# A change to a kernel

A Trainium2 kernel in Tile. Each change is traced through the code before it is run; then its result is given, and at the end why.

## The inputs

From the reference program:

~~~python
kernel_name = 'mk_gnn_resnorm_d1_gnn_r8_2b60a8'
~~~

The reference program's inputs, by name, type and shape:

~~~text
x: float32 [1250, 512]
src: int32 [40000]
dst: int32 [40000]
edge_attr_3: float32 [40000, 3]
edge_weight: float32 [40000]
L0_gnn_W1: float32 [128, 128]
L0_gnn_b1: float32 [128]
L0_gnn_W2: float32 [20, 384]
L0_gnn_b2: float32 [384]
L0_gnn_W3: float32 [128, 384]
L0_gnn_b3: float32 [384]
L0_gnn_U: float32 [128, 128]
L0_gnn_V: float32 [128, 128]
L0_gnn_Wu1: float32 [256, 128]
L0_gnn_bu1: float32 [128]
L0_gnn_Wu2: float32 [128, 384]
L0_gnn_bu2: float32 [384]
~~~

## The kernel

This version passes the check below. Parts that the changes do not touch are left out, as marked.

~~~python
import math
from contextlib import ExitStack
import numpy as np
import concourse.bass as bass
import concourse.tile as tile
from concourse import mybir
from concourse._compat import with_exitstack
F32 = mybir.dt.float32
F16 = mybir.dt.float16
BF16 = mybir.dt.bfloat16
F32R = mybir.dt.float32r
I32 = mybir.dt.int32
# ... lines 13 to 16 left out
P = 128
C = 128
# ... lines 19 to 27 left out
CHUNK = 512
TPC = CHUNK // P
CPG = 4
SHARE = 16
MARGIN = 8
WIN = SHARE + 2 * MARGIN
GSPAN = CPG * SHARE
REACH = GSPAN - SHARE + WIN
KEPT = P - 2 * MARGIN
LOW = 256
PARTS = 5
PACK = 4096.0
REC = 8
GROUP = 4
# ... lines 42 to 69 left out
):
    nc = tc.nc
    n_nodes, width = x.shape
    n_edges = src.shape[0]
    NB = -(-n_nodes // P)
    tail = n_nodes - (NB - 1) * P
    NCH = -(-n_edges // CHUNK)
    NGR = -(-NCH // CPG)
    NCP = NGR * CPG
    sh = Shared()
    sh.x, sh.src, sh.dst, sh.edge_attr, sh.edge_weight, sh.out = (
        x, src, dst, edge_attr, edge_weight, out,
    )
    sh.n_nodes, sh.width, sh.n_edges, sh.NB, sh.tail = n_nodes, width, n_edges, NB, tail
    sh.NCH, sh.NGR, sh.NCP = NCH, NGR, NCP
    const = ctx.enter_context(tc.tile_pool(name="const", bufs=1))
    fields = ctx.enter_context(tc.tile_pool(name="fields", bufs=1))
    sh.counts = fields.tile([P, NB, NGR * GSPAN + REACH - GSPAN], F16, name="counts")
    edges = sh.counts.rearrange("s a n -> s (a n)")[:NCP, : 10 * CHUNK].bitcast(F32)
    sh.att_r, sh.src_r, sh.wgt_r = (
        edges[:, a * CHUNK : (a + n) * CHUNK] for a, n in ((0, 3), (3, 1), (4, 1))
    )
    front_scope = ctx.enter_context(ExitStack())
    front = front_scope.enter_context(tc.tile_pool(name="front", bufs=1))
# ... lines 94 to 96 left out
    rest = n_edges - full * CHUNK
    def load_edges(t, ap, per=1):
# ... lines 99 to 101 left out
        if rest:
            nc.sync.dma_start(
                t[full : full + 1, : rest * per], flat[n:].rearrange("(o e) -> o e", o=1)
# ... lines 105 to 107 left out
    def numbers(shape, pattern, base, step, name):
        t = const.tile(shape, F32, name=name)
        nc.gpsimd.iota(
            t, pattern=pattern, base=base, channel_multiplier=step,
# ... lines 112 to 115 left out
    assert all(0 <= inside - (SHARE * c - MARGIN) < WIN for c in range(full, NCP))
# ... lines 117 to 119 left out
    sh.store = const.tile([P, NB * width * 3 // 2], F32, name="store")
    sh.xt = sh.store[:, : NB * width].rearrange("p (b f) -> p b f", f=width)
    last = n_nodes + MARGIN - (NB - 1) * P
    warm = const.tile([P, 1], F32, name="warm")
    nc.vector.memset(warm, 0.0)
    nc.vector.memset(sh.xt[last // 32 * 32 :, NB - 1, :], 0.0)
# ... lines 126 to 131 left out
    load_all_nodes(nc.scalar, slice(V, width))
    nc.scalar.activation(warm, warm, AF.Silu)
    diff = front.tile([P, P], I32)
    nc.gpsimd.iota(diff, pattern=[[1, P]], base=0, channel_multiplier=-1)
    nc.gpsimd.memset(sh.src_r[unfilled:, :], 0.0)
    nc.gpsimd.memset(sh.wgt_r[unfilled:, :], 1.0)
    part = numbers([P, 1], [[0, 1]], 0, 1, "part")
    lane = numbers([P, P], [[1, P]], 0, 0, "lane")
    half_n = numbers([P, N_RBF], [[1, N_RBF]], 1, 0, "half_n")
    load_all_nodes(nc.gpsimd, slice(0, V))
# ... lines 142 to 145 left out
    room = sh.store[:, NB * width :]
    sh.w1_sb, sh.w3_sb, sh.b3_sb = room[:C, :C], room[:C, C : C + V], room[0:1, C + V : C + 2 * V]
    sh.h_t = room[:C, C + 2 * V : C + 2 * V + NB * P]
    nc.sync.dma_start(sh.w1_sb, w1)
    sh.b1_sb = load(nc.sync, b1.rearrange("(p o) -> p o", o=1), [C, 1], "b1_sb")
    first_last = slice(0, 3, 2)
    bias_f = front.tile([BIAS_ROWS, V + 2 * C], F32, name="bias_f")
    nc.vector.memset(bias_f, 0.0)
    for row in range(0, BIAS_ROWS, 32):
        to = bias_f[row : row + 1, :]
        nc.sync.dma_start(to[:, :V], b3.rearrange("(o f) -> o f", o=1))
        nc.sync.dma_start(
            to[:, V:].rearrange("o (h c) -> o h c", c=C),
# ... lines 159 to 170 left out
    sh.w2_sb = w2_sb
    sh.u_sb = load(nc.gpsimd, u, [C, C], "u_sb")
    sh.v_sb = load(nc.gpsimd, v, [C, C], "v_sb")
    sh.wu1_sb = load(nc.gpsimd, wu1.rearrange("(h p) f -> p h f", p=C), [C, 2, C], "wu1_sb")
    sh.bu1_sb = load(nc.gpsimd, bu1.rearrange("(p o) -> p o", o=1), [C, 1], "bu1_sb")
    sh.wu2_sb = load(
        nc.gpsimd, wu2.rearrange("p (h c) -> p h c", c=C)[:, first_last, :], [C, 2, C], "wu2_sb"
    )
    sh.b3, sh.bu2 = b3, bu2
# ... lines 180 to 182 left out
    nc.vector.tensor_scalar(
        share, part[:NCP, :], float(SHARE), float(-MARGIN), op0=ALU.mult, op1=ALU.add
# ... lines 185 to 187 left out
    sh.ones_r = const.tile([BIAS_ROWS, P], BF16, name="ones_r")
    nc.vector.tensor_copy(sh.ones_r, ones[:BIAS_ROWS, :])
    nc.vector.tensor_scalar(half_n, half_n, 0.5, None, op0=ALU.mult)
    sh.ones, sh.ident, sh.lane, sh.part, sh.half_n = ones, ident, lane, part, half_n
    row_i = front.tile([P, 1], I32)
    nc.vector.tensor_copy(row_i, part)
    nc.vector.tensor_scalar(row_i, row_i, -WIN, None, op0=ALU.bitwise_and)
    place = front.tile([P, 3], F32)
    nc.vector.tensor_copy(place[:, 2:3], row_i)
    nc.vector.scalar_tensor_tensor(
        place[:, 0:1], place[:, 2:3], float(SHARE - WIN) / WIN, part, op0=ALU.mult, op1=ALU.add
# ... lines 199 to 205 left out
    sh.sel = const.tile([P, 2, P], F32, name="sel")
# ... lines 207 to 210 left out
    ends = front.tile([NCP, 2], F32)
    nc.vector.tensor_reduce(ends[:, 0:1], local_r, AX.X, ALU.min)
    nc.vector.tensor_reduce(ends[:, 1:2], local_r, AX.X, ALU.max)
    misses = front.tile([NCP, 1], F32)
    nc.vector.tensor_scalar(ends[:, 1:2], ends[:, 1:2], float(WIN - 1), None, op0=ALU.is_gt)
    nc.vector.scalar_tensor_tensor(
        misses, ends[:, 0:1], 0.0, ends[:, 1:2], op0=ALU.is_lt, op1=ALU.max
# ... lines 218 to 222 left out
    sh.local = fields.tile([P, NGR, TPC * CPG], F32, name="local")
    sh.weight = fields.tile([P, NGR, TPC * CPG], F32, name="weight")
    sh.attr = fields.tile([P, NGR, TPC * CPG, 3], F32, name="attr")
    sh.src_i = fields.tile([P, NGR, TPC * CPG], I32, name="src_i")
    sh.src_f = fields.tile([P, NGR, TPC * CPG], F32, name="src_f")
    def by_tile(ps, t, col, per, to):
# ... lines 229 to 232 left out
        nc.scalar.copy(
            to.rearrange("p g (i j) -> p i g j", i=TPC),
            tp[:, :, :NCP].rearrange("p i (g j) -> p i g j", j=CPG),
        )
    s_ts = []
    def turn_s(b0, n):
# ... lines 239 to 243 left out
        s_ts.append(s_t)
# ... lines 245 to 250 left out
    sh.by_tile = by_tile
# ... lines 252 to 257 left out
    for s_t, span in zip(s_ts[1:], spans[1:]):
        inner_layer(s_t, *span)
    sh.bias = const.tile([BIAS_ROWS, V + 2 * C], BF16, name="bias")
# ... lines 261 to 264 left out
    low_row = slice(BIAS_ROWS - 1, BIAS_ROWS)
    nc.vector.tensor_sub(sh.bias[low_row, :], bias_f[low_row, :], sh.bias[low_row, :])
    sh.table1 = tc.dram_tile([NB * P, V + 2 * C], F32, name="table1")
    sh.table2 = tc.dram_tile([NB * P, width], F32, name="table2")
# ... lines 269 to 277 left out
def by_sixteen(n):
    whole = n // 16 * 16
    return [(first, end) for first, end in ((0, whole), (whole, n)) if end > first]
def load_nodes(engine, sh, to, first, end, cols, at=0):
    low, high, node = places(sh, first)
    if end > first + 1:
        n = P * (end - first)
        engine.dma_start(
            to[:, first - at : end - at, cols],
# ... lines 287 to 289 left out
    for i, j in by_sixteen(high - low):
        engine.dma_start(to[low + i : low + j, first - at, cols], sh.x[node + i : node + j, cols])
# ... lines 292 to 321 left out
def second_table(tc, sh):
    nc = tc.nc
    NB, width, x1, ident = sh.NB, sh.width, sh.x1, sh.ident
    with tc.tile_pool(name="upd1", bufs=1) as one, tc.tile_pool(
        name="upd2", bufs=1
    ) as two, tc.tile_pool(name="ps_upd", bufs=1, space=PSUM) as ps_upd:
# ... lines 328 to 331 left out
        for b in range(NB):
# ... lines 333 to 350 left out
            for i in range(3):
                nc.tensor.matmul(vv_p[:, i, :], vu_t[:, i, :], sh.v_sb, start=True, stop=True)
# ... lines 353 to 360 left out
        for b in range(NB):
# ... lines 362 to 377 left out
            row = two.tile([P, width], F32)
# ... lines 379 to 406 left out
def first_table(tc, sh):
    nc = tc.nc
    NB = sh.NB
    with tc.tile_pool(name="node1", bufs=1) as one, tc.tile_pool(
        name="node2", bufs=2
    ) as two, tc.tile_pool(name="ps_node", bufs=2, space=PSUM) as ps_node:
        s_t = one.tile([C, NB * P], F32)
        h_t = one.tile([C, NB * P], F32)
        for b0 in range(0, NB, 4):
            n = min(4, NB - b0)
            cols = slice(b0 * P, (b0 + n) * P)
# ... lines 418 to 437 left out
def windowed(tc, sh):
    nc = tc.nc
    NB, NGR, NCH, width = sh.NB, sh.NGR, sh.NCH, sh.width
    lane, ident = sh.lane, sh.ident
    last_rows = sh.n_edges - (NCH - 1) * CHUNK
    NP = NB * P
    BANK = 512
    EPG = TPC * CPG
    ROWS = 4
    assert NP == PARTS * LOW and P == 2 * GSPAN and WIN == 2 * SHARE and NGR == 2 * NB
    assert LOW == 2 * P and PARTS * REACH <= BANK and sh.n_nodes + MARGIN <= NP
    def lanes(g, i, j):
        c = g * CPG + j
        if c >= NCH:
            return 0
        n = CHUNK if c < NCH - 1 else last_rows
        return max(0, min(P, n - i * P))
    batches = [(g, i) for g in range(NGR) for i in range(TPC) if lanes(g, i, 0)]
    NT = len(batches)
    def tiles(g, i):
        return [j for j in range(CPG) if lanes(g, i, j)]
    def runs(g, i):
        out = []
        for j in tiles(g, i):
            if out and lanes(g, i, out[-1][-1]) == lanes(g, i, j):
                out[-1].append(j)
            else:
                out.append([j])
        return [(slice(js[0], js[-1] + 1), len(js), lanes(g, i, js[0])) for js in out]
    def group_rows(g):
        return max(j + 1 for j in range(CPG) if lanes(g, 0, j)) * WIN
# ... lines 469 to 475 stand in the diff
        if k < 2:
            return sh.xt[:, b, k * width // 2 : (k + 1) * width // 2].bitcast(BF16)
        at = NB * width + b * width // 2
        return sh.store[:, at : at + width // 2].bitcast(BF16)
    with tc.tile_pool(name="msg", bufs=4) as pool, tc.tile_pool(
        name="rbf", bufs=1
    ) as rbf, tc.manual_schedule(), ExitStack() as banks:
        number = pool.tile([P, LOW], F16, name="number", bufs=1)
        nc.gpsimd.iota(
            number, pattern=[[1, LOW]], base=0, channel_multiplier=0,
            allow_small_or_imprecise_dtypes=True,
        )
        turn = pool.tile([P, 2, N_RBF, EPG], F32, name="turn", bufs=1)
        NE = NGR * EPG
        every = sh.weight.rearrange("p g t -> p (g t)")
        inv = pool.tile([P, V], F32, name="vv", bufs=1)[:, :NE]
        ratio = pool.tile([P, NE], F32, name="ratio", bufs=1)
# ... lines 493 to 500 left out
        part = pool.tile([P, V], F32, name="square", bufs=1)[:, :NE]
# ... lines 502 to 507 left out
        def fades(part):
            if part == 0:
# ... lines 510 to 514 left out
        def floors(to, size):
            nc.vector.tensor_scalar(
                to, src_f, 1.0 / size, -0.5 + 0.5 / size, op0=ALU.mult, op1=ALU.add
            )
            nc.vector.tensor_scalar(to, to, MAGIC, MAGIC, op0=ALU.add, op1=ALU.subtract)
        def split_sources(step):
            if step == 0:
                floors(part, LOW)
                nc.vector.scalar_tensor_tensor(
                    column, part[:, :, None].to_broadcast([P, NE, 2]), float(WIN),
# ... lines 525 to 532 left out
            nc.vector.scalar_tensor_tensor(
                worth, part, -2.0, worth, op0=ALU.mult, op1=ALU.add
# ... lines 535 to 539 left out
        sums = {1: pool.tile([P, width], F32, name="sums_1", bufs=2)}
        nc.gpsimd.memset(sums[1][P - WIN :, :], 0.0)
        def work():
            return ps_work.tile([P, BANK], F32, name="work")
        rows_of, msgs, onehots, turned, hots, spread = {}, {}, {}, {}, {}, {}
        aggs, adjs, ebs, pairs = {}, {}, {}, {}
        sync = mybir.DependencyInfo(mybir.DependencyClass.Sync, mybir.DependencyReason.DATA)
        def gather(t, behind=None):
            g, i = batches[t]
            rows_t = pool.tile([P, CPG, V + 2 * C], F32, name="rows_t", bufs=ROWS)
            for j in tiles(g, i):
                n = lanes(g, i, j)
                got = nc.gpsimd.indirect_dma_start(
# ... lines 553 to 555 left out
                    in_offset=bass.IndirectOffsetOnAxis(
                        ap=sh.src_i[:n, g, i * CPG + j : i * CPG + j + 1], axis=0
                    ),
                )
                if behind is not None and j == 0:
                    tc.add_manual_dep(
                        got.ins, behind.ins.name, sync,
                        reason="so that rows come while PE is ahead of DVE",
                    )
            rows_of[t] = rows_t
        def make_turns(g, n, part):
            shape = [P, n, N_RBF, EPG]
            args = turn[:, :n].rearrange("p g n t -> p (g n t)")
            if part == 0:
                share = ratio[:, g * EPG : (g + n) * EPG].rearrange("p (g t) -> p g t", t=EPG)
# ... lines 571 to 574 left out
            elif part == 1:
                wholes[g] = rbf.tile([P, 2 * N_RBF * EPG], F32, name="whole")[:, : n * N_RBF * EPG]
# ... lines 577 to 579 left out
            elif part == 2:
                nc.vector.tensor_sub(args, args, wholes.pop(g))
            elif part == 3:
                nc.scalar.activation(args, args, AF.Sin, scale=TWO_PI)
        wholes = {}
        basis = pool.tile([P, EPG, FEAT], F32, name="basis", bufs=1)
        nc.gpsimd.memset(basis[:, :, N_RBF:], 0.0)
        nc.gpsimd.memset(basis[:, :, N_RBF], 1.0)
        def make_basis(g):
            nc.vector.tensor_mul(
                basis[:, :, :N_RBF],
                turn[:, (g + 1) % 2 if g else 0].rearrange("p n t -> p t n"),
                fade[:, g * EPG : (g + 1) * EPG, None].to_broadcast([P, EPG, N_RBF]),
            )
        def turn_basis(g):
            tp = work()
            for i in range(TPC):
                nc.tensor.transpose(
                    tp[:, i * P : (i + 1) * P],
                    basis[:, i * CPG : (i + 1) * CPG, :].rearrange("p t f -> p (t f)"), ident,
                )
            turned[g] = pool.tile([P, TPC, P], F32, name="basis_t", bufs=2)
            nc.scalar.copy(turned[g].rearrange("p i e -> p (i e)"), tp)
        def make_hot(g):
            hot = pool.tile([P, EPG, WIN], F32, name="hot", bufs=2)
            nc.vector.tensor_tensor(
                hot,
                lane[:, None, :WIN].to_broadcast([P, EPG, WIN]),
                sh.local[:, g, :, None].to_broadcast([P, EPG, WIN]),
# ... lines 609 to 621 stand in the diff
        def distances(t):
            g, i = batches[t]
            onehots[t] = pool.tile([P, CPG, P], F16, name="one", bufs=3)
            for j in tiles(g, i):
                e = g * EPG + i * CPG + j
                nc.scalar.activation(
                    onehots[t][:, j, :], number[:, :P], AF.Abs, bias=low[:, e : e + 1]
                )
        def mark_sources(t):
            g, i = batches[t]
            for j in tiles(g, i):
                e = g * EPG + i * CPG + j
                one = onehots[t][:, j, :]
                nc.scalar.activation(
                    one, one, AF.Relu, scale=less[:, e : e + 1], bias=worth[:, e : e + 1]
                )
        def edge_factors(t):
            g, i = batches[t]
            eb = ps_work.tile([P, CPG, BANK], F32, name="eb")
            for j in tiles(g, i):
                rows = slice(j * FEAT, j * FEAT + N_RBF + 1)
                made = nc.tensor.matmul(
                    eb[:, j, :V], turned[g][rows, i, :], sh.w2_sb[rows, :],
                    start=True, stop=True,
                )
            ebs[t] = eb
            return made
        def messages(t):
# ... lines 650 to 657 stand in the diff
                    eb[:m, js, None, :C].to_broadcast([m, n, 3, C]),
                )
            msgs[t] = msg
        def make_pair(t):
            g, i = batches[t]
            pair = pool.tile([P, CPG, PARTS * WIN], F16, name="pair", bufs=2)
            for js, n, m in runs(g, i):
                e = g * EPG + i * CPG + js.start
                shape = [m, n, PARTS * WIN // 2, 2]
                nc.vector.tensor_tensor(
                    pair[:m, js, :].rearrange("p t (l h) -> p t l h", h=2),
                    number[:m, : PARTS * WIN].rearrange("p (l h) -> p l h", h=2)[
                        :, None
                    ].to_broadcast(shape),
                    column[:m, e : e + n, None, :].to_broadcast(shape),
                    op=ALU.is_equal,
                )
            pairs[t] = pair
        def add_messages(t):
            g, i = batches[t]
            if i == 0:
                aggs[g] = ps_sum.tile([P, width], F32, name="agg")
            agg, msg, js = aggs[g], msgs.pop(t), tiles(g, i)
            for j in js:
                m = lanes(g, i, j)
                nc.tensor.matmul(
                    agg[j * WIN : (j + 1) * WIN, :], hots[g][:m, i * CPG + j, :],
                    msg[:m, j, :width], start=(i == 0), stop=False, skip_group_check=True,
                )
            for c in range(3):
                for j in js:
# ... lines 689 to 695 stand in the diff
        def count_links(t):
            g, i = batches[t]
            if i == 0:
                adjs[g] = ps_sum.tile([P, BANK], F32, name="adj")
            adj, one, pair, js = adjs[g], onehots.pop(t), pairs.pop(t), tiles(g, i)
            to = adj[:, : PARTS * REACH].rearrange("s (p n) -> s p n", n=REACH)
            for j in js:
                m = lanes(g, i, j)
                at = j * SHARE
                nc.tensor.matmul(
                    to[:, :, at : at + WIN], one[:m, j, :],
                    pair[:m, j, :].rearrange("e (p n) -> e p n", n=WIN),
                    start=(i == 0 and j == js[0]), stop=(i == last_tile(g, j)),
                    skip_group_check=True,
                )
        def close_group(g):
            agg, rows = aggs.pop(g), group_rows(g)
            if g % 2 == 0:
                assert rows == P
                sums[g] = pool.tile([P, width], F32, name="sums_0", bufs=1)
                nc.scalar.copy(sums[g], agg)
            else:
                if rows < KEPT:
                    assert rows == P - WIN
# ... lines 720 to 728 left out
            if g % 2 and g + 2 < NGR:
                assert rows == P
                sums[g + 2] = pool.tile([P, width], F32, name="sums_1", bufs=2)
                nc.scalar.copy(sums[g + 2][P - WIN :, :], agg[P - WIN :, :])
# ... lines 733 to 738 left out
        def keep_counts(g):
            both = boths.pop(g)
# ... lines 741 to 744 left out
            if g:
                to = by_group[:, :, :, g * GSPAN : (g + 1) * GSPAN - (2 * GSPAN - REACH)]
                nc.vector.tensor_add(to, to, both[:, :, :, : REACH - GSPAN])
        boths = {}
        def reach(g):
            return tiles(g, 0)[-1] * SHARE + WIN
# ... lines 751 to 754 left out
        def sum_block(b, k):
            if k == 0:
                blks[b] = work()
            nc.tensor.matmul(
                blks[b], sh.sel[:, k, :], sums.pop(2 * b + k), start=(k == 0), stop=(k == 1)
            )
        def take_block(b):
            blk, xb = blks.pop(b), sh.xt[:, b, :]
            x1 = pool.tile([P, width], F32, name="x1", bufs=2)
# ... lines 764 to 770 left out
        def keep_rest(b):
            both = pool.tile([P, width], F32, name="both_x", bufs=1)
# ... lines 773 to 784 left out
        def times_u(b):
# ... lines 786 to 793 left out
            upd[b].append(vu)
# ... lines 795 to 811 left out
        def lengths(b):
            square = upd[b].pop()
            tp = work()
            over_parts(tp[:, :P], square, True)
            upd[b].append(tp)
        def root(b):
            tp = upd[b].pop()
            n_t = pool.tile([C, P], F32, name="n_t", bufs=1)
            nc.scalar.activation(n_t, tp[:, :P], AF.Sqrt)
            upd[b].append(n_t)
# ... lines 822 to 836 left out
        def factors(b):
# ... lines 838 to 842 left out
            upd[b].append(s1)
# ... lines 844 to 854 left out
        def end_row(b):
            h_t, prod = upd.pop(b)
            sp = work()
            layer(sp[:, :C], h_t, 1, False)
            over_parts(sp[:, :C], prod, False)
            nc.scalar.copy(x1s[b][:, V:], sp[:, :C])
        def part_row(b, k):
            if k < 2:
                nc.scalar.copy(table2(b, k), x1s[b])
            else:
                nc.vector.tensor_sub(table2(b, 2), x1s.pop(b), table2(b, 1))
        def less_part(b):
            nc.vector.tensor_sub(x1s[b], x1s[b], table2(b, 0))
        accs, rest, held = {}, {}, {}
        ACCS = 1 + 2 + CPG
        def accumulator(b):
            if b == ACCS + 1:
                return work()
            if b in (0, ACCS):
                return ps_sum.tile([P, width], F32, name="agg")
            if b in (1, ACCS + 2):
# ... lines 876 to 882 stand in the diff
            to = pool.tile([P, CPG, V + 2 * C], F32, name=name, bufs=bufs)
            return to.rearrange("p h f -> p (h f)").rearrange("p (n f) -> p n f", f=width)
# ... lines 885 to 895 stand in the diff
            nc.sync.dma_start(to[:, :n, :], rows_from(resid, first, n))
# ... lines 897 to 904 stand in the diff
                    nc.tensor.matmul(
                        acc, counts[:, a, b * P : (b + 1) * P], table2(a, k),
                        start=(start and a == first and k == 0),
# ... lines 908 to 921 stand in the diff
                accs[b] = accumulator(b)
            products(accs[b], b, first, end, new, end == NB)
        ending = {}
        def end_out(b):
            row = rest.pop(b)
            nc.vector.tensor_add(row, row, accs.pop(b))
            stats = pool.tile([P, 6], F32, name="stats")
            nc.vector.bn_stats(stats, row)
            moments = pool.tile([P, 2], F32, name="moments")
            nc.vector.bn_aggr(moments, stats)
            scale = pool.tile([P, 2], F32, name="scale")
            nc.scalar.activation(scale[:, 0:1], moments[:, 1:2], AF.Sqrt, bias=eps)
            nc.scalar.activation(scale[:, 1:2], moments[:, 0:1], AF.Identity, scale=-1.0)
            ending[b] = row, scale
        def norm_out(b):
            row, scale = ending.pop(b)
            nc.vector.reciprocal(scale[:, 0:1], scale[:, 0:1])
            nc.scalar.activation(scale[:, 1:2], scale[:, 1:2], AF.Identity, scale=scale[:, 0:1])
            nc.scalar.activation(row, row, AF.Identity, scale=scale[:, 0:1], bias=scale[:, 1:2])
            low, high, node = places(sh, b)
            for i, j in by_sixteen(high - low):
                nc.sync.dma_start(sh.out[node + i : node + j, :], row[low + i : low + j, :])
        last_step = {}
        for t, (g, _) in enumerate(batches):
            last_step[g] = t
        first, early, late, dve = {}, {}, {}, {}
        def at(when, step, rank, fn, *args):
            when.setdefault(step, []).append((rank, fn, args))
        for g in range(NGR):
            end = last_step[g] + 1
            at(early, end, 0, close_group, g)
            at(dve, end, 5, low_counts, g)
            at(dve, end + (2 if g % 2 else 3), 3, keep_counts, g)
        for t in range(NT):
            if t + 1 < NT:
                at(first, t, 9, distances, t + 1)
                at(early, t, 5, mark_sources, t + 1)
        for g in range(1, NGR, 2):
            base, n = 4 * g - 4, min(2, NGR - g)
            at(dve, max(0, base - 3), 4, make_turns, g, n, 0)
            at(dve, max(0, base - 1), 6, make_turns, g, n, 1)
            at(dve, base + 1, 6, make_turns, g, n, 2)
            at(dve, base + 1, 6, make_turns, g, n, 3)
# ... lines 965 to 978 stand in the diff
            begins.append(begin)
            if b < NB - 1:
                assert begin == 8 * b + 8
                at(late, begin, 1, sum_block, b, 0)
                at(first, begin + 1, 1, sum_block, b, 1)
                links_at = (
                    (dve, 1, 1, take_block), (dve, 4, 3, keep_rest), (early, 3, 6, turn_nodes),
                    (early, 4, 1, times_u), (late, 4, 1, times_uv), (late, 5, 1, lengths),
                    (first, 6, 3, root), (late, 6, 1, hidden), (first, 7, 1, curve),
                    (late, 7, 1, factors), (dve, 8, 1, scale_row),
                )
                last = (early, 10, 6)
            else:
                for k in range(2):
                    at(late, begin, 1, sum_block, b, k)
                links_at = (
                    (dve, 0, 3, take_block), (dve, 1, 2, keep_rest), (early, 1, 6, turn_nodes),
                    (early, 2, 1, times_u), (late, 2, 1, times_uv), (late, 3, 1, lengths),
                    (first, 4, 3, root), (early, 4, 1, hidden), (first, 5, 1, curve),
                    (early, 5, 1, factors), (dve, 6, 1, scale_row),
                )
                last = (first, 7, 1)
            for when, step, rank, fn in links_at:
                at(when, begin + step, rank, fn, b)
            when, step, rank = last
            if begin + step < NT:
                ends[b] = end = begin + step
                at(when, end, rank, end_row, b)
                parts = (first, end + 1, 2), (dve, end + 3, 2), (first, end + 4, 2), (dve, end + 4, 3)
            else:
                ends[b] = end = begin + min(step, 9)
                at(first, end, 1, end_row, b)
                parts = ((dve, end, 9),) * 4
            for (when, step, rank), fn, *args in zip(
# ... lines 1013 to 1033 stand in the diff
        for n, (b, a) in enumerate(units):
            when, step = spare[n * len(spare) // len(units)]
            at(when, step, 7, add_out, b, a, a + 1)
        def run(when, step):
            for _, fn, args in sorted(when.get(step, []), key=lambda task: task[0]):
                fn(*args)
        att_r, src_r, wgt_r = sh.att_r, sh.src_r, sh.wgt_r
        def turn_weights():
            sh.by_tile(ps_rows, wgt_r, 0, 1, sh.weight)
        def number_sources():
            nc.vector.tensor_scalar(src_r, src_r.bitcast(I32), float(MARGIN), None, op0=ALU.add)
        def turn_sources():
            sh.by_tile(ps_rows, src_r, 0, 1, sh.src_f)
            nc.vector.tensor_copy(sh.src_i, sh.src_f)
        def turn_attr(k):
            sh.by_tile(ps_rows, att_r, k, 3, sh.attr[:, :, :, k])
        uv_sb = pool.tile([C, C], F32, name="uv", bufs=1)
        with tc.tile_pool(name="ps_rows", bufs=1, space=PSUM) as ps_rows:
            beside = {0: number_sources, 2: turn_sources}
            for b in range(NB):
                if b % 4 == 0:
                    name, bufs = (("rows_t", ROWS), ("msg", 2), ("msg", 2))[b // 4]
                    row = pool.tile([P, CPG, V + 2 * C], F32, name=name, bufs=bufs)
# ... lines 1057 to 1061 left out
                table_row(nc, sh, pp, b, row[:, b % 4, :])
                if b in beside:
                    beside[b]()
            turn_weights()
            ratios()
            cosines()
            for k in range(3):
                make_turns(0, 1, k)
                turn_attr(k)
            make_turns(0, 1, 3)
            fades(0)
            fades(1)
            make_basis(0)
            make_hot(0)
            split_sources(0)
            split_sources(1)
            ut_p = ps_rows.tile([C, C], F32, name="ut")
            nc.tensor.transpose(ut_p, sh.u_sb, ident)
# ... lines 1080 to 1086 stand in the diff
        turn_basis(0)
        distances(0)
        mark_sources(0)
        ahead = 3
        for t in range(min(ahead, NT)):
            gather(t)
        edge_factors(0)
        for t in range(max(*first, *early, *late, *dve) + 1):
            if t < NT:
# ... lines 1096 to 1104 stand in the diff
                count_links(t - 1)
            run(early, t)
            if t + 1 < NT:
                made = edge_factors(t + 1)
            if t + ahead < NT:
                gather(t + ahead, made)
            run(late, t)
            run(dve, t)
        for b in range(ACCS):
            add_out(b, old, NB)
        assert NB == ACCS + 3
        add_out(ACCS + 1, begun.get(ACCS + 1, 0), NB)
        end_out(0)
        add_out(ACCS, begun.get(ACCS, 0), NB)
        end_out(1)
        add_out(ACCS + 2, begun.get(ACCS + 2, 0), NB)
# ... lines 1121 to 1128 stand in the diff
        _general(ctx, tc, sh)
def _general(ctx, tc, sh):
    nc = tc.nc
    n_edges, width, NB = sh.n_edges, sh.width, sh.NB
    lane, ident = sh.lane, sh.ident
    nc.vector.memset(sh.xt[:, NB - 1, :], 0.0)
    nc.scalar.dma_start(
        sh.xt[:, : NB - 1, :], sh.x[: (NB - 1) * P, :].rearrange("(b p) f -> p b f", p=P)
    )
    nc.scalar.dma_start(sh.xt[: sh.tail, NB - 1, :], sh.x[(NB - 1) * P :, :])
    nc.sync.dma_start(sh.b3_sb, sh.b3.rearrange("(o f) -> o f", o=1))
    first_table(tc, sh)
    EP = max(p for p in range(1, P + 1) if n_edges % p == 0)
    EJ = n_edges // EP
    NG = n_edges // (GROUP * P) + NB
    NT = NG * GROUP
    edges = ctx.enter_context(tc.tile_pool(name="edges", bufs=1))
    sh.bu2_sb = edges.tile([P, 2, C], F32, name="bu2_sb")
    for h, first in ((0, 0), (1, 2 * C)):
# ... lines 1148 to 1150 left out
    xt = edges.tile([P, NB, width], F32)
# ... lines 1152 to 1157 left out
    sort_pool = sort_scope.enter_context(tc.tile_pool(name="sort", bufs=1))
# ... lines 1159 to 1164 left out
    assert EJ <= sh.NGR * TPC * CPG
    weight_e = sh.weight.rearrange("p g t -> p (g t)")[:EP, :EJ]
    nc.sync.dma_start(weight_e, sh.edge_weight.rearrange("(p j) -> p j", p=EP))
    before = edges.tile([P, P], F32)
    diff = sort_pool.tile([P, P], I32)
    nc.gpsimd.iota(diff, pattern=[[1, P]], base=0, channel_multiplier=-1)
    nc.vector.tensor_scalar(before, diff, 0.0, None, op0=ALU.is_gt)
# ... lines 1172 to 1174 left out
    nc.gpsimd.iota(
        group_no, pattern=[[1, NG]], base=0, channel_multiplier=0,
        allow_small_or_imprecise_dtypes=True,
    )
    zeros = edges.tile([P, width], F32)
    nc.vector.memset(zeros, 0.0)
    records = tc.dram_tile([P * NT, REC], F32, name="records")
    sums1 = tc.dram_tile([NG * P, width], F32, name="sums1")
    sums2 = tc.dram_tile([NG * P, width], F32, name="sums2")
    slots = edges.tile([P, NT, REC], F32)
    nc.gpsimd.memset(slots, 0.0)
    nc.gpsimd.memset(slots[:, :, 3], 1.0)
    nc.gpsimd.memset(slots[:, :, 4], -1.0)
    nc.sync.dma_start(records.rearrange("(p t) f -> p t f", t=NT), slots)
# ... lines 1189 to 1208 left out
    end = edges.tile([P, NB], F32)
    first = sort_pool.tile([EP, NB], F32)
    with tc.tile_pool(name="ps_sort", bufs=1, space=PSUM) as ps_sort:
# ... lines 1212 to 1222 left out
        nc.vector.tensor_tensor_scan(end, ones[:, :NB], groups, 0.0, op0=ALU.mult, op1=ALU.add)
        nc.vector.tensor_sub(start, end, groups)
# ... lines 1225 to 1233 left out
    slot = sort_pool.tile([EP, EJ], F32)
    nc.vector.tensor_reduce(slot, upto.rearrange("p b j -> p j b"), AX.X, ALU.add)
    slot_i = sort_pool.tile([EP, EJ], I32)
    nc.vector.tensor_copy(slot_i, slot)
# ... lines 1238 to 1242 left out
    nc.vector.scalar_tensor_tensor(row_i, lane_i, float(NT), tile_i, op0=ALU.mult, op1=ALU.add)
    scatters = []
    for j in range(EJ):
# ... lines 1246 to 1251 left out
        tc.declare_no_dep(st.ins, group="scatters", reason="each edge has a slot of its own")
        tc.add_to_no_dep_group("scatters", st.ins)
        scatters.append(st)
# ... lines 1255 to 1261 left out
    nc.vector.tensor_scalar(last_f, end, -1.0, float(P), op0=ALU.add, op1=ALU.mult)
    last_i = edges.tile([P, NB], I32)
    nc.vector.tensor_scalar(last_i, last_f, sh.part, None, op0=ALU.add)
    sort_scope.close()
    got = nc.sync.dma_start(slots, records.rearrange("(p t) f -> p t f", t=NT))
# ... lines 1267 to 1269 left out
    src_i = edges.tile([P, NT], I32)
    nc.vector.tensor_copy(src_i, slots[:, :, 5])
    basis = edges.tile([P, NT, FEAT], F32)
# ... lines 1273 to 1275 left out
    TQ = NT // NQ
    with tc.tile_pool(name="rbf", bufs=2) as rbf:
        for q in range(NQ):
            ts = slice(q * TQ, (q + 1) * TQ)
            wave = waves(nc, rbf, turns(nc, rbf, slots[:, ts, 3], sh.half_n, TQ), TQ)
            damp(nc, rbf, slots[:, ts, 3], wave, basis[:, ts, :], TQ)
    def edge_sums(table, sums, begin, finish, add, pool, ps_agg):
# ... lines 1283 to 1285 left out
        def close_group(g):
            total_g = pool.tile([P, width], F32, name="total_g", bufs=4)
            nc.vector.scalar_tensor_tensor(
                total_g, running[0], keep[:, g : g + 1], aggs.pop(g), op0=ALU.mult, op1=ALU.add
# ... lines 1290 to 1292 left out
        for step in range(NT + LAG):
            t = step
            if t < NT:
# ... lines 1296 to 1302 left out
                begin(t, rows_t)
                hots[t] = pool.tile([P, P], F32, name="hot", bufs=4)
                nc.vector.tensor_scalar(hots[t], lane, slots[:, t, 4:5], None, op0=ALU.is_equal)
            t = step - LAG
            if t >= 0:
                g, i = divmod(t, GROUP)
                if i == 0:
                    aggs[g] = ps_agg.tile([P, width], F32, name="agg")
                nc.tensor.matmul(
                    aggs[g], hots.pop(t), finish(t), start=(i == 0), stop=(i == GROUP - 1)
# ... lines 1313 to 1316 left out
        for b in range(NB):
            block = pool.tile([P, width], F32, name="block", bufs=4)
# ... lines 1319 to 1325 left out
    with tc.tile_pool(name="msg", bufs=4) as pool, tc.tile_pool(
# ... lines 1327 to 1329 left out
    ) as ps_bt, tc.manual_schedule():
# ... lines 1331 to 1338 left out
        def edge_factors(t):
# ... lines 1340 to 1342 left out
            ebs[t] = ps_eb.tile([P, V], F32, name="eb")
            rows = slice(i * FEAT, i * FEAT + N_RBF + 1)
# ... lines 1345 to 1347 left out
        def begin1(t, rows_t):
            if t + LEAD < NT:
                edge_factors(t + LEAD)
            eb = ebs.pop(t)
            msg = pool.tile([P, V + 2 * C], F32, name="msg")
            nc.vector.tensor_mul(msg[:, V:], rows_t[:, V:], eb[:, C:])
            along = pool.tile([P, V], F32, name="along")
            for k in range(3):
                nc.scalar.activation(
                    along[:, k * C : (k + 1) * C], msg[:, V + C :], AF.Copy,
                    scale=slots[:, t, k : k + 1],
                )
            nc.vector.tensor_mul(
                by_component(msg[:, :V]),
                by_component(rows_t[:, :V]),
                eb[:, None, :C].to_broadcast([P, 3, C]),
            )
            msgs[t] = msg, along
        def finish1(t):
            msg, along = msgs.pop(t)
            nc.vector.tensor_add(msg[:, :V], msg[:, :V], along)
            return msg[:, : V + C]
# ... lines 1370 to 1383 left out
    ) as ps_agg:
        nc.vector.tensor_add(xt, xt, x1)
        def add2(b, block):
            nc.vector.tensor_add(x1[:, b, :], xt[:, b, :], block)
            n = P if b < NB - 1 else sh.tail
            y = pool.tile([P, width], F32, name="y")
            normalize(tc, sh, pool, x1[:, b, :], y, 0, n, b * P)
        rows_of = {}
        with tc.manual_schedule():
            edge_sums(sh.table2, sums2, rows_of.__setitem__, rows_of.pop, add2, pool, ps_agg)
# ... lines 1394 to 1399 left out
def kernel(**inputs):
# ... lines 1401 to 1404 left out
    for name in _INS:
        a = np.ascontiguousarray(inputs[name])
        arrays[f"in_{name}_dram"] = a
        args.append(
# ... lines 1409 to 1412 left out
    for i, (shape, dtype) in enumerate(_OUTS):
        args.append(
# ... lines 1415 to 1422 left out
~~~

## The check

Each version is built for the chip and then run in the instruction-level simulator with its race detector on. The run must end, and the outputs must be finite and agree with the reference within bounds. A version can fail by a data race, a semaphore race, a deadlock, NaN or inf, wrong values, a read of memory that it has not written, or a refusal by the build. The simulator fills memory that was never written with NaN and refuses most reads of bytes that still belong to an earlier tile. Tile gives a tile its slot at its first write; tiles of one tag take their slots in the order in which the code first writes them, while other ready work may be reordered; a deadlock over slots is found when the kernel is built.

## Change 1, to the kernel above

~~~diff
--- before.py
+++ after.py
@@ -469,7 +469,7 @@
     def last_tile(g, j):
         return max(i for i in range(TPC) if lanes(g, i, j))
     resid = tc.dram_tile([NP, width], F32, name="resid")
-    spilled = tc.dram_tile([NP, width], F32, name="spilled")
+    spilled = tc.dram_tile([(NB + 2) * P, width], F32, name="spilled")
     counts = sh.counts
     by_group = counts.rearrange("s (p h) n -> s h p n", h=2)
     def table2(b, k):
@@ -609,13 +609,13 @@
                 op=ALU.is_equal,
             )
             hots[g] = hot
-        def make_spread(g, half):
-            if half == 0:
-                spread[g] = pool.tile([P, EPG, 3, WIN], F32, name="spread", bufs=2)
-            n = EPG // 2
-            at = slice(half * n, (half + 1) * n)
+        def make_spread(t):
+            g, i = batches[t]
+            spread[t] = pool.tile([P, CPG, 3, WIN], F32, name="spread", bufs=3)
+            n = len(tiles(g, i))
+            at = slice(i * CPG, i * CPG + n)
             nc.vector.tensor_mul(
-                spread[g][:, at],
+                spread[t][:, :n],
                 hots[g][:, at, None, :].to_broadcast([P, n, 3, WIN]),
                 sh.attr[:, g, at, :, None].to_broadcast([P, n, 3, WIN]),
             )
@@ -650,8 +650,10 @@
             g, i = batches[t]
             eb, rows_t = ebs.pop(t), rows_of.pop(t)
             msg = pool.tile([P, CPG, V + 2 * C], F32, name="msg", bufs=2)
-            for js, n, m in runs(g, i):
+            for k, (js, n, m) in enumerate(runs(g, i)):
                 nc.vector.tensor_mul(msg[:m, js, V:], rows_t[:m, js, V:], eb[:m, js, C:V])
+                if k == 0:
+                    make_spread(t)
                 nc.vector.tensor_mul(
                     msg[:m, js, :V].rearrange("p t (k c) -> p t k c", k=3),
                     rows_t[:m, js, :V].rearrange("p t (k c) -> p t k c", k=3),
@@ -689,7 +691,7 @@
                     m = lanes(g, i, j)
                     nc.tensor.matmul(
                         agg[j * WIN : (j + 1) * WIN, c * C : (c + 1) * C],
-                        spread[g][:m, i * CPG + j, c, :], msg[:m, j, width:],
+                        spread[t][:m, j, c, :], msg[:m, j, width:],
                         start=False, stop=(i == last_tile(g, j) and c == 2),
                         skip_group_check=True,
                     )
@@ -876,7 +878,7 @@
                 return ps_sum.tile([P, BANK], F32, name="adj")
             if b == 2:
                 return ps_sum.tile([P, BANK], F32, name="begun")
-            if b == 3:
+            if "eb" not in held:
                 held["eb"] = ps_work.tile([P, CPG, BANK], F32, name="eb")
             return held["eb"][:, b - 3, :]
         def five_rows(name, bufs):
@@ -885,11 +887,11 @@
         def rows_from(ap, first, n):
             return ap[first * P : (first + n) * P, :].rearrange("(n p) f -> p n f", p=P)
         def load_begun(first):
-            n = min(5, len(begun) - first)
+            n = min(5, len(chains) - first)
             to = five_rows("rows_t", ROWS)
             nc.sync.dma_start(to[:, :n, :], rows_from(spilled, first, n))
             for k in range(n):
-                partial[first + k] = to[:, k, :]
+                partial.setdefault(row_order[first + k][0], []).append(to[:, k, :])
         def load_rest(first):
             n = min(5, NB - first)
             to = five_rows("msg", 2)
@@ -897,8 +899,8 @@
             for k in range(n):
                 b = first + k
                 rest[b] = to[:, k, :]
-                if b in partial:
-                    nc.gpsimd.tensor_add(rest[b], rest[b], partial.pop(b))
+                for part in partial.pop(b, ()):
+                    nc.gpsimd.tensor_add(rest[b], rest[b], part)
         def products(acc, b, first, end, start, stop):
             for a in range(first, end):
                 for k in range(3):
@@ -908,14 +910,16 @@
                         stop=(stop and a == end - 1 and k == 2),
                     )
         begun, partial = {}, {}
-        def begin_out(b, a, last):
-            if a == 0:
+        def begin_out(chain, a):
+            b, begin, end = chain
+            if a == begin:
                 accs[b] = ps_sum.tile([P, BANK], F32, name="begun")
-            products(accs[b], b, a, a + 1, a == 0, last)
-            if last:
+            products(accs[b], b, a, a + 1, a == begin, a == end - 1)
+            if a == end - 1:
                 to = pool.tile([P, width], F32, name="begun", bufs=2)
                 nc.scalar.copy(to, accs.pop(b))
-                nc.sync.dma_start(spilled[b * P : (b + 1) * P, :], to)
+                n = row_order.index(chain)
+                nc.sync.dma_start(spilled[n * P : (n + 1) * P, :], to)
         def add_out(b, first, end):
             new = b not in accs
             if new:
@@ -965,14 +969,10 @@
             at(dve, base + 2, 4, make_hot, g)
             at(dve, base + 2, 5, make_basis, g)
             at(first, base + 3, 1, turn_basis, g)
-            at(dve, base + 3, 2, make_spread, g, 0)
-            at(dve, base + 4, 2, make_spread, g, 1)
             if n > 1:
                 at(dve, base + 3, 4, make_basis, g + 1)
                 at(early, base + 5, 1, turn_basis, g + 1)
                 at(dve, base + 5, 3, make_hot, g + 1)
-                at(dve, base + 6, 2, make_spread, g + 1, 0)
-                at(dve, base + 7, 2, make_spread, g + 1, 1)
         begins, ends = [], {}
         for b in range(NB):
             begin = last_step[2 * b + 1] + 1
@@ -1013,21 +1013,32 @@
                 parts, (part_row, less_part, part_row, part_row), (b,) * 4, (0, None, 1, 2)
             ):
                 at(when, step, rank, fn, *(a for a in args if a is not None))
-        slots = ((7, late), (6, early), (0, early), (1, late), (3, late), (5, late), (2, late), (4, late))
-        for c, of in zip(range(4, NB), ((0,), (1, 2), (3, 4), (5,), (6,), (7,))):
-            units = []
-            for k, b in enumerate(of):
-                n = begun[b] = c - 1 if k == len(of) - 1 else c - 2
-                units += [(b, a, a == n - 1) for a in range(n)]
-            of_steps = sorted(
-                (slots[k % len(slots)] for k in range(len(units))), key=lambda slot: slot[0]
-            )
-            for (b, a, ends_b), (step, when) in zip(units, of_steps):
-                at(when, begins[c - 1] + step, 8, begin_out, b, a, ends_b)
+        chains = (
+            (0, 0, 3), (1, 0, 3), (2, 0, 3), (3, 0, 4), (4, 0, 4), (5, 0, 5),
+            (0, 3, 5), (1, 3, 5), (6, 0, 6), (2, 3, 6), (7, 0, 7), (3, 4, 7),
+        )
+        row_order = sorted(chains)
+        for b, _, end in row_order:
+            begun[b] = end
+        units = [(chain, a) for chain in chains for a in range(*chain[1:])]
+        slots = (
+            (0, early), (1, late), (2, late), (3, late), (4, early),
+            (4, late), (5, late), (6, late), (7, early), (7, late),
+        )
+        after = 0
+        free_slots = [(8 * c + step, when) for c in range(4, NB) for step, when in slots]
+        for chain, a in units:
+            ready = max(ends[a] + 5, last_step[2 * chain[0] + 1] + 4, after)
+            while free_slots[0][0] < ready:
+                free_slots.pop(0)
+            step, when = free_slots.pop(0)
+            at(when, step, 8, begin_out, chain, a)
+            after = step + 1 if a == chain[2] - 1 else step
         free = last_step[NGR - 1] + 2
-        for first_b in range(0, NB, 5):
-            at(dve, NT, 8, load_begun, first_b)
-            at(dve, free + 1, 8, load_rest, first_b)
+        for k, first_row in enumerate(range(0, len(chains), 5)):
+            at(dve, NT - 3 + k, 8, load_begun, first_row)
+        for k, first_b in enumerate(range(0, NB, 5)):
+            at(dve, NT + k, 1 if k == 0 else 8, load_rest, first_b)
         old = NB - 1
         units = [(b, a) for a in range(old) for b in range(ACCS) if a >= begun.get(b, 0)]
         spare = [(when, step) for step in range(free, ends[NB - 1] + 1) for when in (first, early, late)]
@@ -1080,7 +1091,11 @@
             ut = pool.tile([C, P], F32, name="n_t", bufs=1)
             nc.scalar.copy(ut, ut_p)
             uv_p = ps_rows.tile([C, C], F32, name="uv_p")
-            nc.tensor.matmul(uv_p, ut, sh.v_sb, start=True, stop=True)
+            r1 = pool.tile([C, C], mybir.dt.float32r, name="r1", bufs=1)
+            nc.vector.tensor_copy(r1, sh.v_sb)
+            r2 = pool.tile([C, C], mybir.dt.float32r, name="r2", bufs=1)
+            nc.vector.tensor_copy(r2, ut[:, :C])
+            nc.tensor.matmul(uv_p, r2, r1, start=True, stop=True)
             nc.scalar.copy(uv_sb, uv_p)
         ps_work = banks.enter_context(tc.tile_pool(name="ps_work", bufs=1, space=PSUM))
         ps_sum = banks.enter_context(tc.tile_pool(name="ps_sum", bufs=1, space=PSUM))
@@ -1096,9 +1111,6 @@
                 messages(t)
             if t < NT:
                 make_pair(t)
-            if t == 0:
-                make_spread(0, 0)
-                make_spread(0, 1)
             run(first, t)
             if 1 <= t <= NT:
                 add_messages(t - 1)
@@ -1121,8 +1133,9 @@
         order = (*range(ACCS), ACCS + 1, ACCS, ACCS + 2)
         for k in range(2, NB):
             norm_out(order[k - 2])
+            if k == NB - 1:
+                norm_out(order[k - 1])
             end_out(order[k])
-        norm_out(order[-2])
         norm_out(order[-1])
 def general(tc, sh):
     with ExitStack() as ctx:
~~~

### Trace

1. Hunks in order.
   - `spilled` grows to (NB+2)*P rows.
   - `make_spread(t)` writes one `[P, CPG, 3, WIN]` tile per batch, tag `spread`, bufs 3.
   - `messages` calls it after the first run's first multiply.
   - `add_messages` reads `spread[t][:m, j, c, :]`.
   - `accumulator` creates the four-bank `eb` tile for whichever of b=3..6 comes first.
   - `load_begun`, `load_rest` and `begin_out` work on chains, lists of partials and `row_order`.
   - The scheduled `make_spread` entries go.
   - Chains, slots and load steps are new.
   - The UV product takes float32r copies `r1`, `r2`.
   - The `t == 0` spread calls go.
   - The last `norm_out` calls are reordered.

2. Sizes. `NP == PARTS * LOW` gives 1280 rows, so NB=10 and NGR=20. The assertion `begin == 8 * b + 8` gives four batches per group up to block 8. The last group has fewer chunks (`rows == P - WIN` when short), and its full chunks still give four batches, so NT=80. ACCS=7. `width` is 512, with C=128 and V=384.

3. Does each spread exist before PE reads it? `messages(t)` at step t writes it, and `add_messages(t)` runs at step t+1. At t=0 the call stands in `messages(0)`, after `make_hot(0)`. For odd g, `make_hot(g)` is at base+2 = 4g-2 and the first use is step 4g. For g+1 it is at 4g+1, and the use is at 4g+4. At g=1 that is steps 2 and 4. `hots[g]` is always there.

4. Are the indices right? The old index was `i * CPG + j` in a 16-wide tile. The new one is j, with source `at = slice(i*CPG, i*CPG+n)`. `tiles(g, i)` is a prefix of 0..3, because lanes only shrink at the last chunks, so n entries from j=0 match. In group 19 a shorter chunk makes a second run, yet `k == 0` calls once and n counts all tiles. Every j read is written.

5. Can the spread slots block? The tile at t takes the slot of t-3, whose last PE read is in step t-2. DVE waits on work issued earlier in the program. Bytes per partition: before 2*16*3*32*4 = 12288, now 3*4*3*32*4 = 4608. `r1` and `r2` add 512 each, so SBUF use falls.

6. Chain schedule by hand. `ends[b]` = 8b+18 for b<8, 81 for b=8, 87 for b=9. The parts of `table2(a)` are finished by dve of end+4, and `ready` asks for ends[a]+5. `keep_counts(2b+1)` runs on dve at last_step+3, and `ready` asks for last_step+4. `keep_counts(2b)` is earlier still, and the next group's overlap add starts at column (2b+2)*64, in block b+1. Both operands are therefore written before the matmul.

7. The slots themselves. (0,0,3) takes 32 early, 33, and 39 early. (1,0,3) takes 40, 41, 42. (2,0,3) takes 43, 44, 44. (3,0,4) takes 45, 46, 47, 47 (block 3 ready at 47). (4,0,4) takes 48 to 51. (5,0,5) ends at 55. (0,3,5) is at 56, 57 and (1,3,5) at 58, 59. (6,0,6) runs 60 to 63. (2,3,6) is at 64 to 66. (7,0,7) starts at 67 and ends at 71, with block 6 ready at 71. (3,4,7) is at 72 to 74. The list, which reaches step 79, never empties.

8. Do two chains hold the one `begun` bank together? `after = step + 1` at a chain's end forces the next start to a later step, after the ACT copy of the previous chain in program order. `accs.pop(b)` precedes the next chain of the same b, so `accs` holds no stale entry. `start` is set at a == begin, k == 0 only. The Trainium skill's PSUM page says the first matmul clears the bank's bits and later ones accumulate, which fits one open group per bank.

9. Is the sum over a complete? b=0: 0..3, 3..5; b=1 the same; b=2: 0..3, 3..6; b=3: 0..4, 4..7; b=4..7 single. Since `row_order` is sorted, `begun` ends as 5,5,6,7,4,5,6,7. `add_out` takes a >= begun[b]. Blocks 8 and 9 start at 0 in the tail. Nothing is doubled or dropped.

10. Spill rows: 12 chains and NB+2 = 12 rows, each written at `row_order.index(chain)` and read back under the same index, so `partial` lists the right b. The last spill is traced at step 74 and the loads at 77, 78, 79, with counts 5, 5, 2. The DRAM tile carries the read-after-write dependency.

11. Could `load_begun` claim a busy `rows_t` slot? The last `gather(79)` is traced at step 76. The load at 77 takes the slot of gather 76, read by `messages(76)`; the load at 78 that of 77; the load at 79 that of 78. All readers come earlier in program order.

12. `load_rest(0)` at dve 80 takes the slot of msg 78, read by PE in step 79. `load_rest(5)` at dve 81 takes that of msg 79, read in step 80. Is residual block 9 written by then? `keep_rest(9)` is on dve at begin+1 = 81 with rank 2, and the load has rank 8, so the write is traced first. `keep_rest(8)` is at 76. All partials exist by 79. The adds run on GpSimd over SBUF operands.

13. `accumulator`. The `add_out` units start with a=4, b=4 (begun[4]=4), before b=3. The old `b == 3` test would have missed this; `"eb" not in held` catches it, and `b - 3` spans banks 0..3. There are 25 units over 21 spare entries in steps 81..87. The a=8 units begin at n=18, entry 15, step 86, after the parts of block 8 on dve 81. `eb` was last read by `messages(79)`, and `agg` and `adj` of group 19 are drained in step 80. Banks stay 1+4+3 = 8.

14. Tail: `order` is 0..6, 8, 7, 9. At k=9, `norm_out(order[7])`, then `norm_out(order[8])`, whose `ending` came at k=8, then `end_out(order[9])`, then the last `norm_out`. Each block is normalised once.

15. float32r product. DVE writes `r1` from `v_sb` and `r2` from `ut[:, :C]`, both SBUF, so the rounding is done by a real producer. Both operands share the dtype, are 128x128, and the output is fp32 in `uv_p`. Does the lost mantissa matter? It touches only the small weight product UV, with one rounding per weight, then a layer and a normalisation. The Trainium skill does not say how many bits float32r keeps, and the bound is not printed. This remains the one numeric doubt, expected small.

16. Weighing. No order, slot or index fault follows from the lines. The riskiest new access is `load_rest(5)` reading block 9 of `resid` in the step that writes it; the ranks 2 and 8 on dve close it. The float32r rounding is the remaining risk, so the forecast is a pass.

Verdict before the run: it passes the check (chance of passing: 77 in 100).

### Result

The version passed the check.

## Why change 1 passed

A near version deadlocked:

~~~text
DeadlockException: Deadlock detected!
Tile spread_857 (needed by I-858, InstTensorTensor from kernel.py::617) is waiting for a slot of tag 'spread' (without tag= or offset=, a tile's tag is its name) of pool 'msg' (bufs=1); all of that tag's slots are held by spread_678.
Tile eb_893 (needed by I-894, InstMatmult from kernel.py::643) is waiting for a slot of tag 'eb' (without tag= or offset=, a tile's tag is its name) of pool 'ps_work' (bufs=1); all of that tag's slots are held by eb_839.
If the tiles on a line above must be live at the same time, raise bufs= for their tag or give some of them another tag.
  line 1423, in kernel: with tile.TileContext(nc) as tc:
~~~

From that version to this one (the hunks that bear on the fault; 7 others are left out):

~~~diff
--- before.py
+++ after.py
@@ -610,11 +610,11 @@
             )
             hots[g] = hot
-        def make_spread(g, half):
-            if half == 0:
-                spread[g] = pool.tile([P, EPG, 3, WIN], F32, name="spread", bufs=1)
-            n = EPG // 2
-            at = slice(half * n, (half + 1) * n)
+        def make_spread(t):
+            g, i = batches[t]
+            spread[t] = pool.tile([P, CPG, 3, WIN], F32, name="spread", bufs=3)
+            n = len(tiles(g, i))
+            at = slice(i * CPG, i * CPG + n)
             nc.vector.tensor_mul(
-                spread[g][:, at],
+                spread[t][:, :n],
                 hots[g][:, at, None, :].to_broadcast([P, n, 3, WIN]),
                 sh.attr[:, g, at, :, None].to_broadcast([P, n, 3, WIN]),
@@ -651,6 +651,8 @@
             eb, rows_t = ebs.pop(t), rows_of.pop(t)
             msg = pool.tile([P, CPG, V + 2 * C], F32, name="msg", bufs=2)
-            for js, n, m in runs(g, i):
+            for k, (js, n, m) in enumerate(runs(g, i)):
                 nc.vector.tensor_mul(msg[:m, js, V:], rows_t[:m, js, V:], eb[:m, js, C:V])
+                if k == 0:
+                    make_spread(t)
                 nc.vector.tensor_mul(
                     msg[:m, js, :V].rearrange("p t (k c) -> p t k c", k=3),
@@ -690,5 +692,5 @@
                     nc.tensor.matmul(
                         agg[j * WIN : (j + 1) * WIN, c * C : (c + 1) * C],
-                        spread[g][:m, i * CPG + j, c, :], msg[:m, j, width:],
+                        spread[t][:m, j, c, :], msg[:m, j, width:],
                         start=False, stop=(i == last_tile(g, j) and c == 2),
                         skip_group_check=True,
@@ -966,12 +970,8 @@
             at(dve, base + 2, 5, make_basis, g)
             at(first, base + 3, 1, turn_basis, g)
-            at(dve, base + 3, 2, make_spread, g, 0)
-            at(dve, base + 4, 2, make_spread, g, 1)
             if n > 1:
                 at(dve, base + 3, 4, make_basis, g + 1)
                 at(early, base + 5, 1, turn_basis, g + 1)
                 at(dve, base + 5, 3, make_hot, g + 1)
-                at(dve, base + 6, 2, make_spread, g + 1, 0)
-                at(dve, base + 7, 2, make_spread, g + 1, 1)
         begins, ends = [], {}
         for b in range(NB):
@@ -1101,7 +1112,4 @@
             if t < NT:
                 make_pair(t)
-            if t == 0:
-                make_spread(0, 0)
-                make_spread(0, 1)
             run(first, t)
             if 1 <= t <= NT:
~~~

The easiest place to break was the slot of `spread`. Now `make_spread(t)` runs inside `messages(t)` with `bufs=3`. Its tile takes the slot of batch t-3, whose last reader, `add_messages(t-3)`, is issued in step t-2, so DVE waits only for earlier work.

The near version has `bufs=1`, one tile per group, and writes group g+1 at `base + 6`. For g=1, `make_spread(2, 0)` stands on DVE in step 6. It needs the slot of group 1, whose last reader is `add_messages(7)` in step 8. That reader needs `messages(7)`, which stands on DVE in step 7, behind the waiting write. PE stops at `edge_factors(8)`, since the only `eb` slot is freed by `messages(7)`.

The message shows both waits: `spread_857` held by `spread_678`, and `eb_893` held by `eb_839`. It names no groups, so groups 2 and 1, and batches 8 and 7, are likely. The write for group 1 at step 3 needs only `add_messages(3)`, whose `messages(3)` comes earlier, so it closes. The kernel before the change had `bufs=2` there.

The deciding rule, from the message and the code: a slot's release must not depend on work queued behind its waiter.

On a chip. No chip run of this version is shown, and a pass in the simulator leaves that open.

The trace in hindsight. The forecast was right. Step 5 decided it: the slot of t-3 is last read in step t-2, before the write in step t, and the sizes 12288 and 4608 bytes recount. The recount also confirms the chain steps 32 to 74, 25 units over 21 entries with the a=8 units from step 86, 12 spill rows, and loads at 77, 78 and 79. Step 15 rested on left-out lines and a guess about float32r; the pass settles that rounding for this check's bounds. Step 13 leans on lines left out for the draining of `adj`. Step 16 named `load_rest(5)` as riskiest; the near run shows the `spread` slots as another tight place.

To carry over. When a tile's `bufs` or the step of its first write changes under a manual schedule, find the last reader of the tile that holds the slot and check that nothing it needs is queued behind the new write on the same engine.
